# A change to a kernel

A Trainium2 kernel in Tile. Each change is traced through the code before it is run; then its result is given, and at the end why.

## The inputs

From the reference program:

~~~python
kernel_name = 'mk_adj_resnorm_d2_adj_64_36567a'
def setup_inputs(seed: int = 0):
    np.random.seed(seed)
    _w = jnp.asarray
    def _rec_inputs():
        import jax
        import jax.numpy as jnp
        _gk = jax.random.key(seed)
        x = -0.0002928 + 1 * jax.random.normal(jax.random.fold_in(_gk, 1), (8, 2048, 64), jnp.float32)
        _w = (1.0 + jnp.arange(2048, dtype=jnp.float32)) ** -0.5
        _w = _w / _w.mean()
        _pij = jnp.clip(0.00390625 * _w[:, None] * _w[None, :], 0.0, 1.0)
        _a = jax.random.uniform(jax.random.fold_in(_gk, 2), (2048, 2048)) < _pij
        _a = jnp.logical_or(_a, jnp.swapaxes(_a, -1, -2))
        _a = jnp.logical_or(_a, jnp.eye(2048, dtype=bool))
        _af = _a.astype(jnp.float32)
        _af = _af / jnp.maximum(_af.sum(-1, keepdims=True), 1.0)
        adj = _af
        return x, adj
    x, adj = _rec_inputs()
    def _L0_gnn_setup():
        import jax, jax.numpy as jnp
        import numpy as np
        key = jax.random.key(seed)
        ks = jax.random.split(key, 5)
        B, N, IN, OUT, K, D = (32, 2048, 64, 64, 3, 16)
        x = jax.random.normal(ks[0], (B, N, IN), dtype=jnp.float32)
        A = jax.random.uniform(ks[1], (N, N), dtype=jnp.float32)
        A = A / jnp.sum(A, axis=-1, keepdims=True)
        embedding = jax.random.normal(ks[2], (N, D), dtype=jnp.float32) * 0.3
        weight = jax.random.normal(ks[3], (D, K, IN, OUT), dtype=jnp.float32) * 0.1
        bias = jax.random.normal(ks[4], (D, OUT), dtype=jnp.float32) * 0.1
        return {'x': x, 'A': A, 'embedding': embedding, 'weight': weight, 'bias': bias}
    _L0_gnn_all = _L0_gnn_setup()
    _L0_gnn_in = {k: v for k, v in _L0_gnn_all.items() if k in ('embedding', 'weight', 'bias', )}
    del _L0_gnn_all
    def _L1_gnn_setup():
        import jax, jax.numpy as jnp
        import numpy as np
        CHEB_K = 3
        EMBED_DIM = 16
        DIM_IN = 64
        DIM_OUT = 64
        key = jax.random.key(seed)
        k1, k2, k3, k4, k5 = jax.random.split(key, 5)
        B, N, C, D = (32, 2048, DIM_IN, EMBED_DIM)
        x = jax.random.normal(k1, (B, N, C), dtype=jnp.float32)
        node_embeddings = jax.random.normal(k2, (N, D), dtype=jnp.float32)
        lap = jax.random.normal(k3, (N, N), dtype=jnp.float32) / jnp.sqrt(jnp.float32(N))
        weights_pool = jax.random.normal(k4, (D, CHEB_K + 1, C, DIM_OUT), dtype=jnp.float32) * 0.05
        bias_pool = jax.random.normal(k5, (D, DIM_OUT), dtype=jnp.float32) * 0.05
        return {'x': x, 'node_embeddings': node_embeddings, 'lap': lap, 'weights_pool': weights_pool, 'bias_pool': bias_pool}
    _L1_gnn_all = _L1_gnn_setup()
    _L1_gnn_in = {k: v for k, v in _L1_gnn_all.items() if k in ('node_embeddings', 'weights_pool', 'bias_pool', )}
    del _L1_gnn_all
    return {
        "x": x,
        "adj": adj,
        "L0_gnn_embedding": _L0_gnn_in["embedding"],
        "L0_gnn_weight": _L0_gnn_in["weight"],
        "L0_gnn_bias": _L0_gnn_in["bias"],
        "L1_gnn_node_embeddings": _L1_gnn_in["node_embeddings"],
        "L1_gnn_weights_pool": _L1_gnn_in["weights_pool"],
        "L1_gnn_bias_pool": _L1_gnn_in["bias_pool"],
    }
~~~

## The kernel

This version passes the check below.

~~~python
from contextlib import ExitStack
import concourse.bass as bass
import concourse.tile as tile
from concourse import mybir
from concourse.masks import make_identity
from concourse._compat import with_exitstack
F32 = mybir.dt.float32
F32R = mybir.dt.float32r
AF = mybir.ActivationFunctionType
ALU = mybir.AluOpType
AX = mybir.AxisListType
P = 128
N = 2048
B = 8
C = 64
D = 16
NJ = N // P
BC = B * C
NB = 256
NBLK = N // NB
SB = NB // P
BQ = BC // P
GROUPS = NB * B // P
LN_EPS = 1e-5
V0 = C // 2
V1 = C // 4
class Pinned:
    def __init__(self, tc, engine):
        self._tc, self._engine = tc, engine
    def __getattr__(self, name):
        f = getattr(self._engine, name)
        def call(*args, **kwargs):
            return self._tc.keep_in_program_order(f(*args, **kwargs))
        return call
@with_exitstack
def two_graph_layers(ctx: ExitStack, tc: tile.TileContext, x, x_t, adj_b, layers, out):
    nc = tc.nc
    PSUM = bass.MemoryType.PSUM
    pe, dve, act, pool = (Pinned(tc, e) for e in (nc.tensor, nc.vector, nc.scalar, nc.gpsimd))
    sp = Pinned(tc, nc.sync)
    const = ctx.enter_context(tc.tile_pool(name="const", bufs=1))
    feat = ctx.enter_context(tc.tile_pool(name="feat", bufs=1))
    stream = ctx.enter_context(tc.tile_pool(name="stream", bufs=4))
    wgt = ctx.enter_context(tc.tile_pool(name="wgt", bufs=1))
    two = ctx.enter_context(tc.tile_pool(name="two", bufs=2))
    one = ctx.enter_context(tc.tile_pool(name="one", bufs=1))
    four = ctx.enter_context(tc.tile_pool(name="four", bufs=4))
    small = ctx.enter_context(tc.tile_pool(name="small", bufs=2))
    dram = ctx.enter_context(tc.tile_pool(name="dram", bufs=1, space=bass.MemoryType.DRAM))
    ps_acc = ctx.enter_context(tc.tile_pool(name="ps_acc", bufs=2, space=PSUM))
    ps_big = ctx.enter_context(tc.tile_pool(name="ps_big", bufs=2, space=PSUM))
    def heads(t):
        return t.rearrange("p (b c) -> p b c", b=B)
    def big(name):
        return ps_big.tile([P, 2, 512], F32, tag="big", name=name)
    def copy(i, dst, src, scale=None):
        if i % 2:
            act.activation(dst, src, AF.Copy, scale=scale or 1.0)
        elif scale:
            dve.tensor_scalar(dst, src, scale, None, op0=ALU.mult)
        else:
            dve.tensor_copy(dst, src)
    X = [None] * NJ
    U = [None] * NJ
    def new_x(j):
        X[j] = feat.tile([P, BC], F32, tag=f"x{j}", name=f"x{j}")
        return X[j]
    for j in range(NJ):
        act.dma_start(out=new_x(j), in_=x[j * P:(j + 1) * P, :])
    def halves(a, h, lo):
        dve.tensor_copy(h, a)
        dve.tensor_tensor(lo, a, h.bitcast(F32), op=ALU.subtract)
        return h.bitcast(F32), lo.bitcast(F32)
    raw = []
    for li, (emb_t, _, _, bias) in enumerate(layers):
        e = two.tile([P, NB], F32, tag="acc", name="eraw")
        pool.dma_start(out=e, in_=emb_t.rearrange("d (c n) -> (d c) n", c=NBLK))
        b = four.tile([D, C], F32, tag="f2k", name="braw")
        pool.dma_start(out=b, in_=bias)
        raw.append((e, b))
    ident = const.tile([P, P], F32, tag="ident", name="ident")
    make_identity(nc, ident)
    eps = const.tile([P, 1], F32, tag="eps", name="eps")
    nc.vector.memset(eps, LN_EPS)
    mask = const.tile([P, 4], F32, tag="mask", name="mask")
    e01 = [const.tile([P, 2, NB], F32R, tag=f"e01{i}", name=f"e01{i}") for i in range(2)]
    es = [const.tile([P, NB], F32R, tag=f"es{i}", name=f"es{i}") for i in range(2)]
    bst = [const.tile([P, C], F32R, tag=f"bst{i}", name=f"bst{i}") for i in range(2)]
    s1 = const.tile([P, N], F32R, tag="s1", name="s1")
    for t in (*e01, *bst, *es, s1):
        nc.gpsimd.memset(t.bitcast(F32), 0.0)
    cst = const.tile([P, NJ], F32, tag="cst", name="cst")
    inv = const.tile([P, NJ], F32, tag="inv", name="inv")
    estk = []
    for li, (e, b) in enumerate(raw):
        hl = one.tile([P, 2, NB], F32R, tag="sq", name="hl")
        eh = halves(e, hl[:, 0, :], hl[:, 1, :])
        hb = four.tile([D, 2, C], F32R, tag="f2k", name="hb")
        bh = halves(b, hb[:, 0, :], hb[:, 1, :])
        ed = dram.tile([4 * D, N], F32, tag=f"ed{li}", name=f"ed{li}")
        for q in range(4):
            pool.dma_start(out=ed[q * D:(q + 1) * D, :].rearrange("d (c n) -> (d c) n", c=NBLK), in_=eh[q % 2])
            pool.dma_start(out=bst[li][q * D:(q + 1) * D, :].bitcast(F32), in_=bh[q // 2])
        if li == 1:
            for q in range(4):
                pool.dma_start(out=s1[q * D:(q + 1) * D, :].bitcast(F32),
                               in_=ed[(q // 2) * D:(q // 2 + 1) * D, :])
        estk.append(ed)
    dve.tensor_reduce(mask, ident.rearrange("p (q n b) -> p n q b", q=4, n=4), AX.XY, ALU.add)
    wd = {k: [dram.tile([P, 8, P], F32, tag=f"wd{k}{c}", name=f"wd{k[0]}{k[1]}{c}") for c in range(v // 8)]
          for k, v in {(0, 0): V0, (0, 1): V1, (1, 0): V0, (1, 1): V0}.items()}
    raw_weights = {}
    def load_weights(li, kk, c):
        part = slice(8 * c, 8 * c + 8)
        a = one.tile([P, 8, P], F32, tag="wraw", name="wraw")
        act.dma_start(out=a, in_=layers[li][1][kk][:, part, :])
        third = None
        if kk == 0:
            third = one.tile([P, 8, C], F32, tag="wthird", name="wthird")
            act.dma_start(out=third, in_=layers[li][2][:, part, :])
        raw_weights[li, kk, c] = a, third
    def split_weights(li, kk, c):
        a, third = raw_weights.pop((li, kk, c))
        if kk == 0:
            dve.tensor_tensor(a[:, :, 0:C], a[:, :, 0:C], third, op=ALU.subtract)
        s = one.tile([P, 8, P], F32R, tag="wsplit", name="wsplit")
        dve.tensor_copy(s, a)
        for r in (32, 96):
            dve.tensor_tensor(s[r:r + 32, :, :], a[r:r + 32, :, :], s[r:r + 32, :, :].bitcast(F32),
                              op=ALU.subtract)
        pool.dma_start(out=wd[li, kk][c], in_=s.bitcast(F32))
    bxd = {(li, j): dram.tile([NB * B, C], F32, tag=f"bx{li}{j}", name=f"bx{li}{j}")
           for li in range(2) for j in range(NBLK)}
    pd = {(li, j): dram.tile([P, GROUPS * C], F32, tag=f"pd{li}{j}", name=f"pd{li}{j}")
          for li in range(2) for j in range(NBLK)}
    x1d = [dram.tile([NB * B, C], F32, tag=f"x1d{j}", name=f"x1d{j}") for j in range(NBLK)]
    cd = [dram.tile([2, SB, P], F32, tag=f"cd{j}", name=f"cd{j}") for j in range(NBLK)]
    def rows_of(t):
        return t.rearrange("(s p) o -> p s o", p=P)
    class Stage:
        def __init__(self, n, li, kk, j):
            self.n, self.li, self.kk, self.j = n, li, kk, j
            self.half = (li, kk) == (0, 1)
            self.units = C // 2 if self.half else C
            self.e01 = e01[n % 2]
            self.t = None
        def load_e(self):
            queue = pool if self.n == 0 else sp
            cols = slice(self.j * NB, (self.j + 1) * NB)
            for h in range(2):
                queue.dma_start(out=self.e01[64 * h:64 * h + 64, h, :].bitcast(F32), in_=estk[self.li][:, cols])
            if self.half:
                sp.dma_start(out=es[self.j % 2][0:4 * D, :].bitcast(F32), in_=estk[1][:, cols])
            if (self.li, self.kk) == (1, 1):
                self.c = two.tile([P, 2, NB], F32, tag="c", name="c")
                sp.dma_start(out=self.c, in_=cd[self.j].rearrange("k s p -> k (s p)").partition_broadcast(P))
        def load_acc(self):
            self.acc = two.tile([P, GROUPS, C], F32, tag="acc", name="acc")
            if self.kk == 0:
                pool.dma_start(out=self.acc, in_=rows_of(bxd[self.li, self.j]))
            else:
                sp.dma_start(out=self.acc, in_=pd[self.li, self.j].rearrange("p (s o) -> p s o", o=C))
        def features(self):
            if self.t is None:
                self.t = two.tile([P, NB, B], F32, tag="t", name="t")
            return self.t
        def load_xt(self):
            t = self.features()
            sp.dma_start(out=t[0:C, :, :], in_=x_t[:, self.j * NB:(self.j + 1) * NB, :])
        def bias(self):
            ps = big("pb")
            for s in range(SB):
                pe.matmul(ps[:, s, 0:C], self.e01[:, 0, s * P:(s + 1) * P], bst[self.li], start=True, stop=True)
            for s in range(SB):
                j = SB * self.j + s
                bx = four.tile([P, BC], F32, tag="f2k", name="bx")
                dve.tensor_tensor(heads(bx), heads(X[j]), ps[:, s, None, 0:C].to_broadcast([P, B, C]), op=ALU.add)
                rows = bxd[self.li, self.j].rearrange("(n b) o -> n b o", b=B)[s * P:(s + 1) * P]
                pool.dma_start(out=rows, in_=heads(bx))
        def weights(self, g):
            if g % 4 == 0:
                self.ws = two.tile([P, 8, P], F32R, tag="wst", name="wst")
                sp.dma_start(out=self.ws.bitcast(F32), in_=wd[self.li, self.kk][g // 4])
            if g == 0:
                room = wgt.tile([P, NB * C], F32, tag="w", name="w")
                self.room = room[:, NB * self.units:]
                self.w = room[:, 0:NB * self.units].rearrange("p (n o) -> p n o", n=NB)
            ps = big("pw")
            psv = ps.rearrange("p a (u n) -> p (a u) n", n=NB)
            for i in range(4):
                pe.matmul(psv[:, i, :], self.ws[:, 2 * (g % 4) + i // 2, :], self.e01[:, i % 2, :],
                          start=True, stop=True)
            copy(g if not self.half else 1, self.w[:, :, 4 * g:4 * g + 4], psv.rearrange("p u n -> p n u"))
        def apply(self, c):
            ps = big("po")
            s0 = 4 * c
            t = self.t.rearrange("p n b -> p (n b)")
            for s in range(4):
                for q in range(4):
                    n0 = (s0 + s) * 16 + 4 * q
                    rows, nodes = slice(n0 * B, n0 * B + 32), slice(n0, n0 + 4)
                    if self.half:
                        for h in range(2):
                            r = slice(64 * h, 64 * h + 64)
                            pe.matmul(ps[32 * q:32 * q + 32, h, s * P:(s + 1) * P], t[r, rows],
                                      self.w[r, nodes, :].rearrange("p n o -> p (n o)"), start=True, stop=True)
                    else:
                        psv = ps.rearrange("p a (s x) -> p (a s) x", s=2)
                        pe.matmul(psv[32 * q:32 * q + 32, s, :], t[:, rows],
                                  self.w[:, nodes, :].rearrange("p n o -> p (n o)"), start=True, stop=True)
            acc = self.acc[:, s0:s0 + 4, :]
            for i in range(4):
                if self.half:
                    for h in range(2):
                        dst = acc[:, :, 32 * h:32 * h + 32]
                        src = ps[:, h, :].rearrange("p (s n o) -> p s n o", s=4, n=4)[:, :, i, :]
                        dve.scalar_tensor_tensor(dst, src, mask[:, i:i + 1], dst, op0=ALU.mult, op1=ALU.add)
                else:
                    src = ps.rearrange("p a (s n o) -> p (a s) n o", s=2, n=4)[:, :, i, :]
                    dve.scalar_tensor_tensor(acc, src, mask[:, i:i + 1], acc, op0=ALU.mult, op1=ALU.add)
        def post(self, part, s0=0, s1=GROUPS):
            a = self.acc[:, s0:s1, :]
            flat = a.rearrange("p s o -> p (s o)")
            g = s1 - s0
            if self.kk == 0:
                if part == 0:
                    pool.dma_start(out=pd[self.li, self.j], in_=flat)
                return
            if part == 0:
                mean = small.tile([P, GROUPS], F32, tag="mean", name="mean")[:, 0:g]
                dve.tensor_reduce(mean, a, AX.X, ALU.add)
                dve.tensor_scalar(mean, mean, 1.0 / C, None, op0=ALU.mult)
                dve.tensor_tensor(a, a, mean[:, :, None].to_broadcast([P, g, C]), op=ALU.subtract)
                self.sq = one.tile([P, GROUPS, C], F32, tag="sq", name="sq")[:, 0:g, :]
                act.activation(self.sq.rearrange("p s o -> p (s o)"), flat, AF.Square)
            elif part == 1:
                dev = small.tile([P, GROUPS], F32, tag="dev", name="dev")[:, 0:g]
                dve.tensor_reduce(dev, self.sq, AX.X, ALU.add)
                act.activation(dev, dev, AF.Sqrt, bias=eps, scale=1.0 / C)
                self.dev = dev
            else:
                rstd = small.tile([P, GROUPS], F32, tag="rstd", name="rstd")[:, 0:g]
                dve.reciprocal(rstd, self.dev)
                dve.tensor_tensor(a, a, rstd[:, :, None].to_broadcast([P, g, C]), op=ALU.mult)
                if self.li == 1:
                    rows = slice(self.j * NB * B + s0 * P, self.j * NB * B + s1 * P)
                    sp.dma_start(out=rows_of(out[rows, :]), in_=a)
                    return
                pool.dma_start(out=rows_of(x1d[self.j]), in_=a)
                nodes = x1d[self.j].rearrange("(n b) o -> n (b o)", b=B)
                for s in range(SB):
                    pool.dma_start(out=new_x(SB * self.j + s), in_=nodes[s * P:(s + 1) * P, :])
        def turn(self, k, slabs):
            ps = big("pt")
            psv = ps.rearrange("p a (q n) -> p (a q) n", n=P)
            for s in range(SB):
                for q in range(BQ):
                    pe.transpose(psv[:, s * BQ + q, :], slabs[SB * self.j + s][:, q * P:(q + 1) * P], ident)
            t = self.features()
            for s in range(SB):
                for par in range(2):
                    src = psv[64 * par:64 * par + 64, s * BQ:(s + 1) * BQ, :]
                    copy(s, t[64 * k:64 * k + 64, s * P:(s + 1) * P, par::2], src.rearrange("p q n -> p n q"))
        def graph(self):
            if self.kk == 0:
                return [(self.product_u(), self.end_u)]
            v = (self.turned(U, self.adjacency()), self.end_v)
            return [v] if self.li == 0 else [v, (self.turned(X, self.softmax()), self.end_z)]
        def adjacency(self):
            a = None
            for m in range(NJ):
                if m % 4 == 0:
                    a = stream.tile([P, 4, NB], F32, tag="a", name="a")
                    sp.dma_start(out=a, in_=adj_b[self.j][:, m:m + 4, :])
                yield a[:, m % 4, :]
        def softmax(self):
            for m in range(NJ):
                yield self.p[m // 2][:, m % 2, :]
        def product_u(self):
            self.acc_u = ps_acc.tile([P, SB, BC], F32, tag="acc", name="pu")
            for m, a in enumerate(self.adjacency()):
                for s in range(SB):
                    pe.matmul(self.acc_u[:, s, :], a[:, s * P:(s + 1) * P], X[m],
                              start=(m == 0), stop=(m == NJ - 1))
                    yield 2
        def end_u(self):
            for s in range(SB):
                j = SB * self.j + s
                U[j] = feat.tile([P, BC], F32, tag=f"u{j}", name=f"u{j}")
                copy(s, U[j], self.acc_u[:, s, :])
        def turned(self, stationary, moving):
            self.acc_t = ps_acc.tile([P, BQ, NB], F32, tag="acc", name="pv")
            for m, a in enumerate(moving):
                for q in range(BQ):
                    pe.matmul(self.acc_t[:, q, :], stationary[m][:, q * P:(q + 1) * P], a,
                              start=(m == 0 and q % 2 == 0), stop=(m == NJ - 1 and q % 2 == 1))
                    yield 1
        def end_v(self):
            t = self.features()
            for h in range(2 if self.half else 1):
                for par in range(2):
                    src = self.acc_t[64 * par:64 * par + 64, :, :].rearrange("p q n -> p n q")
                    copy(1 - h, t[64 * h:64 * h + 64, :, par::2], src, 2.0)
        def end_z(self):
            t = self.features()
            for par in range(2):
                r = slice(64 * par, 64 * par + 64)
                dve.tensor_tensor(t[64:128, :, par::2], self.acc_t[r, :, :].rearrange("p q n -> p n q"),
                                  self.c[r, 1, :, None].to_broadcast([64, NB, BQ]), op=ALU.mult)
        def scores(self, c):
            ps = big("ps")
            for i in range(2):
                m = 2 * c + i
                pe.matmul(ps[:, 0, i * NB:(i + 1) * NB], s1[:, m * P:(m + 1) * P], self.e01[:, 0, :],
                          start=True, stop=True)
            p = four.tile([P, 2, NB], F32, tag="f2k", name="p")
            dve.scalar_tensor_tensor(p, ps[:, 0, :].rearrange("p (m n) -> p m n", m=2), 0.0,
                                     self.c[:, 0, None, :].to_broadcast([P, 2, NB]),
                                     op0=ALU.max, op1=ALU.subtract)
            act.activation(p.rearrange("p m n -> p (m n)"), p.rearrange("p m n -> p (m n)"), AF.Exp)
            self.p[c] = p
        def scores_of_rows(self, s, h):
            ps = big("pr")
            for i in range(2):
                at = (2 * h + i) * 512
                pe.matmul(ps[:, i, :], es[self.j % 2][:, s * P:(s + 1) * P], s1[:, at:at + 512],
                          start=True, stop=True)
            dve.tensor_scalar(self.room[:, s * N + h * 1024:s * N + (h + 1) * 1024],
                              ps.rearrange("p a x -> p (a x)"), 0.0, None, op0=ALU.max)
        def statistics(self, s):
            j = SB * self.j + s
            r = self.room[:, s * N:(s + 1) * N]
            dve.tensor_reduce(cst[:, j:j + 1], r, AX.X, ALU.max)
            low = small.tile([P, 1], F32, tag="low", name="low")
            dve.tensor_scalar(low, cst[:, j:j + 1], -1.0, None, op0=ALU.mult)
            total = small.tile([P, 1], F32, tag="total", name="total")
            act.activation(r, r, AF.Exp, bias=low, accum_out=total)
            dve.reciprocal(inv[:, j:j + 1], total)
        def store_c(self):
            for k, a in enumerate((cst, inv)):
                pool.dma_start(out=cd[self.j][k].rearrange("s p -> p s"),
                               in_=a[:, SB * self.j:SB * self.j + SB])
    later = [(0, 1, c) for c in range(V1 // 8)] + [(1, k, c) for k in range(2) for c in range(V0 // 8)]
    stages = [Stage(n, n // 16, n // 8 % 2, n % 8) for n in range(32)]
    stages[0].load_e()
    for c in range(V0 // 8):
        load_weights(0, 0, c)
        split_weights(0, 0, c)
    plans = [{} for _ in stages]
    def put(n, i, f, *args):
        plans[n].setdefault(i, []).append((f, args))
    def spread(n, first, last, jobs):
        for i, job in enumerate(jobs):
            put(n, first + (last - first) * i // max(len(jobs) - 1, 1), *job)
    for n, st in enumerate(stages):
        late = n < 24
        weights = [(st.weights, g) for g in range(st.units // 4)]
        if st.half:
            spread(n + 1, 2, 18, weights)
        elif late:
            spread(n + 1, 2, 36, weights)
        else:
            spread(n, 50 if n == 24 else 24, 124, weights)
        if n + 1 < len(stages):
            if st.kk == 0:
                put(n + 1, 4, st.turn, 1, U)
            at = 20 if st.half else 38 if late else 12
            for c in range(4):
                put(n + 1, at + c + (8 * (c // 2) if st.half else 0), st.apply, c)
            for k in range(3):
                put(n + 1, at + (14 if st.half else 6) + 4 * k, st.post, k)
            put(n, 54 if 8 < n < 16 else 44 if n < 25 else 30, stages[n + 1].load_e)
        if st.kk == 0:
            put(*((n, 30) if n else (1, 1)), st.bias)
            if st.li == 0:
                put(n, 20, st.load_xt)
            else:
                put(n, 50, st.turn, 0, X)
        put(*((n, 48) if n else (1, 26)), st.load_acc)
        if st.half:
            for s in range(SB):
                for h in range(2):
                    put(n + 1, 36 + 12 * s + 4 * h, st.scores_of_rows, s, h)
                put(n + 1, 44 + 12 * s, st.statistics, s)
            put(n + 1, 62, st.store_c)
        if (st.li, st.kk) == (1, 1):
            st.p = [None] * 8
            for c in range(8):
                put(n, 40 + 8 * c, st.scores, c)
        if n < len(later):
            put(*((n, 10) if n else (n, 50)), load_weights, *later[n])
            put(n + 1, 0, split_weights, *later[n])
    for n, st in enumerate(stages):
        done = 0
        todo = sorted(plans[n])
        def catch_up():
            while todo and todo[0] <= done:
                for f, args in plans[n][todo.pop(0)]:
                    f(*args)
        for product, end in st.graph():
            for k in product:
                done += k
                catch_up()
            end()
        done = 1000
        catch_up()
    for c in range(4):
        stages[-1].apply(c)
        for k in range(3):
            stages[-1].post(k, 4 * c, 4 * c + 4)
def kernel(x, adj, L0_gnn_embedding, L0_gnn_weight, L0_gnn_bias,
           L1_gnn_node_embeddings, L1_gnn_weights_pool, L1_gnn_bias_pool):
    import numpy as np
    import concourse.bacc as bacc
    from concourse.bass_utils import run_bass_kernel_spmd
    def laid(a, shape, order, flat):
        return np.ascontiguousarray(np.asarray(a).reshape(shape).transpose(order)).reshape(flat)
    def four_times(a):
        return np.ascontiguousarray(np.repeat(a[:, None], 4, axis=1)).reshape(P, *a.shape[2:])
    arrays = {
        "x": laid(x, (B, N, C), (1, 0, 2), (N, BC)),
        "x_t": laid(x, (B, N, C), (2, 1, 0), (C, N, B)),
        "adj_b": laid(adj, (NBLK, NB, NJ, P), (0, 3, 2, 1), (NBLK, P, NJ, NB)),
    }
    for li, (emb, weight, bias) in enumerate((
            (L0_gnn_embedding, L0_gnn_weight, L0_gnn_bias),
            (L1_gnn_node_embeddings, L1_gnn_weights_pool, L1_gnn_bias_pool))):
        weight = np.asarray(weight)
        arrays[f"embt{li}"] = laid(emb, (N, D), (1, 0), (D, N))
        arrays[f"bias{li}"] = laid(bias, (D, C), (0, 1), (D, C))
        arrays[f"w{li}0"] = four_times(laid(weight[:, 0:2], (D, 2, C, V0, 2), (4, 0, 3, 1, 2), (2, D, V0, P)))
        arrays[f"w{li}2"] = four_times(laid(weight[:, 2], (D, C, V0, 2), (3, 0, 2, 1), (2, D, V0, C)))
        if li:
            arrays["w11"] = four_times(laid(weight[:, 2:4], (D, 2, C, V0, 2), (4, 0, 3, 1, 2), (2, D, V0, P)))
        else:
            arrays["w01"] = four_times(laid(weight[:, 2], (D, C, 2, V1, 2), (4, 0, 3, 2, 1), (2, D, V1, P)))
    nc = bacc.Bacc("TRN2", target_bir_lowering=False, num_devices=1, dynamic_dma_scratch_size=4096)
    ap = {name: nc.dram_tensor(f"in_{name}", a.shape, mybir.dt.from_np(a.dtype), kind="ExternalInput").ap()
          for name, a in arrays.items()}
    out = nc.dram_tensor("out", (N * B, C), F32, kind="ExternalOutput").ap()
    layers = [(ap[f"embt{li}"], (ap[f"w{li}0"], ap[f"w{li}1"]), ap[f"w{li}2"], ap[f"bias{li}"])
              for li in range(2)]
    with tile.TileContext(nc) as tc:
        two_graph_layers(tc, ap["x"], ap["x_t"], ap["adj_b"], layers, out)
    r = run_bass_kernel_spmd(nc, [{f"in_{name}": a for name, a in arrays.items()}], core_ids=[0])
    return laid(r.results[0]["out"], (N, B, C), (1, 0, 2), (B, N, C))
~~~

## The check

Each version is built for the chip and then run in the instruction-level simulator with its race detector on. The run must end, and the outputs must be finite and agree with the reference within bounds. A version can fail by a data race, a semaphore race, a deadlock, NaN or inf, wrong values, a read of memory that it has not written, or a refusal by the build. The simulator fills memory that was never written with NaN and refuses most reads of bytes that still belong to an earlier tile. Tile gives a tile its slot at its first write; tiles of one tag take their slots in the order in which the code first writes them, while other ready work may be reordered; a deadlock over slots is found when the kernel is built.

## Change 1, to the kernel above

~~~diff
--- before.py
+++ after.py
@@ -110,20 +110,20 @@
     wd = {k: [dram.tile([P, 8, P], F32, tag=f"wd{k}{c}", name=f"wd{k[0]}{k[1]}{c}") for c in range(v // 8)]
           for k, v in {(0, 0): V0, (0, 1): V1, (1, 0): V0, (1, 1): V0}.items()}
     raw_weights = {}
-    def load_weights(li, kk, c):
+    def load_weights(li, kk, c, room=None):
         part = slice(8 * c, 8 * c + 8)
-        a = one.tile([P, 8, P], F32, tag="wraw", name="wraw")
+        a = room[0] if room else one.tile([P, 8, P], F32, tag="wraw", name="wraw")
         act.dma_start(out=a, in_=layers[li][1][kk][:, part, :])
         third = None
         if kk == 0:
-            third = one.tile([P, 8, C], F32, tag="wthird", name="wthird")
+            third = room[1] if room else one.tile([P, 8, C], F32, tag="wthird", name="wthird")
             act.dma_start(out=third, in_=layers[li][2][:, part, :])
         raw_weights[li, kk, c] = a, third
-    def split_weights(li, kk, c):
+    def split_weights(li, kk, c, room=None):
         a, third = raw_weights.pop((li, kk, c))
         if kk == 0:
             dve.tensor_tensor(a[:, :, 0:C], a[:, :, 0:C], third, op=ALU.subtract)
-        s = one.tile([P, 8, P], F32R, tag="wsplit", name="wsplit")
+        s = room.bitcast(F32R) if room else one.tile([P, 8, P], F32R, tag="wsplit", name="wsplit")
         dve.tensor_copy(s, a)
         for r in (32, 96):
             dve.tensor_tensor(s[r:r + 32, :, :], a[r:r + 32, :, :], s[r:r + 32, :, :].bitcast(F32),
@@ -137,6 +137,23 @@
     cd = [dram.tile([2, SB, P], F32, tag=f"cd{j}", name=f"cd{j}") for j in range(NBLK)]
     def rows_of(t):
         return t.rearrange("(s p) o -> p s o", p=P)
+    class Ahead:
+        def __init__(self, bufs, new, load, order):
+            self.bufs, self.new, self.load = bufs, new, load
+            self.order, self.ready = list(order), []
+        def next(self):
+            while len(self.ready) < self.bufs and self.order:
+                t = self.new()
+                self.load(t, self.order.pop(0))
+                self.ready.append(t)
+            return self.ready.pop(0)
+    adj = Ahead(4, lambda: stream.tile([P, 4, NB], F32, tag="a", name="a"),
+                lambda t, jm: sp.dma_start(out=t, in_=adj_b[jm[0]][:, jm[1]:jm[1] + 4, :]),
+                [(j, m) for _ in range(4) for j in range(NBLK) for m in range(0, NJ, 4)])
+    wst = Ahead(2, lambda: two.tile([P, 8, P], F32R, tag="wst", name="wst"),
+                lambda t, c: sp.dma_start(out=t.bitcast(F32), in_=c),
+                [wd[k][c] for k in ((0, 0), (0, 1), (1, 0), (1, 1)) for _ in range(NBLK)
+                 for c in range((V1 if k == (0, 1) else V0) // 8)])
     class Stage:
         def __init__(self, n, li, kk, j):
             self.n, self.li, self.kk, self.j = n, li, kk, j
@@ -145,15 +162,14 @@
             self.e01 = e01[n % 2]
             self.t = None
         def load_e(self):
-            queue = pool if self.n == 0 else sp
             cols = slice(self.j * NB, (self.j + 1) * NB)
             for h in range(2):
-                queue.dma_start(out=self.e01[64 * h:64 * h + 64, h, :].bitcast(F32), in_=estk[self.li][:, cols])
+                pool.dma_start(out=self.e01[64 * h:64 * h + 64, h, :].bitcast(F32), in_=estk[self.li][:, cols])
             if self.half:
-                sp.dma_start(out=es[self.j % 2][0:4 * D, :].bitcast(F32), in_=estk[1][:, cols])
+                pool.dma_start(out=es[self.j % 2][0:4 * D, :].bitcast(F32), in_=estk[1][:, cols])
             if (self.li, self.kk) == (1, 1):
                 self.c = two.tile([P, 2, NB], F32, tag="c", name="c")
-                sp.dma_start(out=self.c, in_=cd[self.j].rearrange("k s p -> k (s p)").partition_broadcast(P))
+                pool.dma_start(out=self.c, in_=cd[self.j].rearrange("k s p -> k (s p)").partition_broadcast(P))
         def load_acc(self):
             self.acc = two.tile([P, GROUPS, C], F32, tag="acc", name="acc")
             if self.kk == 0:
@@ -179,8 +195,7 @@
                 pool.dma_start(out=rows, in_=heads(bx))
         def weights(self, g):
             if g % 4 == 0:
-                self.ws = two.tile([P, 8, P], F32R, tag="wst", name="wst")
-                sp.dma_start(out=self.ws.bitcast(F32), in_=wd[self.li, self.kk][g // 4])
+                self.ws = wst.next()
             if g == 0:
                 room = wgt.tile([P, NB * C], F32, tag="w", name="w")
                 self.room = room[:, NB * self.units:]
@@ -190,7 +205,7 @@
             for i in range(4):
                 pe.matmul(psv[:, i, :], self.ws[:, 2 * (g % 4) + i // 2, :], self.e01[:, i % 2, :],
                           start=True, stop=True)
-            copy(g if not self.half else 1, self.w[:, :, 4 * g:4 * g + 4], psv.rearrange("p u n -> p n u"))
+            copy(g, self.w[:, :, 4 * g:4 * g + 4], psv.rearrange("p u n -> p n u"))
         def apply(self, c):
             ps = big("po")
             s0 = 4 * c
@@ -231,11 +246,12 @@
                 dve.tensor_reduce(mean, a, AX.X, ALU.add)
                 dve.tensor_scalar(mean, mean, 1.0 / C, None, op0=ALU.mult)
                 dve.tensor_tensor(a, a, mean[:, :, None].to_broadcast([P, g, C]), op=ALU.subtract)
-                self.sq = one.tile([P, GROUPS, C], F32, tag="sq", name="sq")[:, 0:g, :]
-                act.activation(self.sq.rearrange("p s o -> p (s o)"), flat, AF.Square)
+                if s0 == 0:
+                    self.sq = one.tile([P, GROUPS, C], F32, tag="sq", name="sq")
+                act.activation(self.sq[:, s0:s1, :].rearrange("p s o -> p (s o)"), flat, AF.Square)
             elif part == 1:
                 dev = small.tile([P, GROUPS], F32, tag="dev", name="dev")[:, 0:g]
-                dve.tensor_reduce(dev, self.sq, AX.X, ALU.add)
+                dve.tensor_reduce(dev, self.sq[:, s0:s1, :], AX.X, ALU.add)
                 act.activation(dev, dev, AF.Sqrt, bias=eps, scale=1.0 / C)
                 self.dev = dev
             else:
@@ -244,7 +260,7 @@
                 dve.tensor_tensor(a, a, rstd[:, :, None].to_broadcast([P, g, C]), op=ALU.mult)
                 if self.li == 1:
                     rows = slice(self.j * NB * B + s0 * P, self.j * NB * B + s1 * P)
-                    sp.dma_start(out=rows_of(out[rows, :]), in_=a)
+                    (pool if s1 - s0 == GROUPS else sp).dma_start(out=rows_of(out[rows, :]), in_=a)
                     return
                 pool.dma_start(out=rows_of(x1d[self.j]), in_=a)
                 nodes = x1d[self.j].rearrange("(n b) o -> n (b o)", b=B)
@@ -270,8 +286,7 @@
             a = None
             for m in range(NJ):
                 if m % 4 == 0:
-                    a = stream.tile([P, 4, NB], F32, tag="a", name="a")
-                    sp.dma_start(out=a, in_=adj_b[self.j][:, m:m + 4, :])
+                    a = adj.next()
                 yield a[:, m % 4, :]
         def softmax(self):
             for m in range(NJ):
@@ -303,10 +318,12 @@
                     copy(1 - h, t[64 * h:64 * h + 64, :, par::2], src, 2.0)
         def end_z(self):
             t = self.features()
-            for par in range(2):
-                r = slice(64 * par, 64 * par + 64)
-                dve.tensor_tensor(t[64:128, :, par::2], self.acc_t[r, :, :].rearrange("p q n -> p n q"),
-                                  self.c[r, 1, :, None].to_broadcast([64, NB, BQ]), op=ALU.mult)
+            for half in range(SB):
+                n = slice(half * P, half * P + P)
+                for par in range(2):
+                    r = slice(64 * par, 64 * par + 64)
+                    dve.tensor_tensor(t[64:128, n, par::2], self.acc_t[r, :, n].rearrange("p q n -> p n q"),
+                                      self.c[r, 1, n, None].to_broadcast([64, P, BQ]), op=ALU.mult)
         def scores(self, c):
             ps = big("ps")
             for i in range(2):
@@ -343,9 +360,11 @@
     later = [(0, 1, c) for c in range(V1 // 8)] + [(1, k, c) for k in range(2) for c in range(V0 // 8)]
     stages = [Stage(n, n // 16, n // 8 % 2, n % 8) for n in range(32)]
     stages[0].load_e()
+    room = wgt.tile([P, NB * C], F32, tag="w", name="w")[:, 0:V0 // 8 * 2560].rearrange("p (c v x) -> p c v x", v=8, x=320)
     for c in range(V0 // 8):
-        load_weights(0, 0, c)
-        split_weights(0, 0, c)
+        load_weights(0, 0, c, (room[:, c, :, 0:P], room[:, c, :, 2 * P:2 * P + C]))
+    for c in range(V0 // 8):
+        split_weights(0, 0, c, room[:, c, :, P:2 * P])
     plans = [{} for _ in stages]
     def put(n, i, f, *args):
         plans[n].setdefault(i, []).append((f, args))
@@ -355,41 +374,44 @@
     for n, st in enumerate(stages):
         late = n < 24
         weights = [(st.weights, g) for g in range(st.units // 4)]
-        if st.half:
+        if n == 15:
+            spread(n, 44, 62, weights)
+        elif st.half:
             spread(n + 1, 2, 18, weights)
         elif late:
-            spread(n + 1, 2, 36, weights)
+            spread(n + 1, 1, 34, weights)
         else:
-            spread(n, 50 if n == 24 else 24, 124, weights)
+            spread(n, 52 if n == 24 else 28, 124, weights)
         if n + 1 < len(stages):
             if st.kk == 0:
-                put(n + 1, 4, st.turn, 1, U)
-            at = 20 if st.half else 38 if late else 12
+                put(n + 1, 37, st.turn, 1, U)
+            at, gap, posts = (6, 11, 26) if n == 15 else (20, 11, 42) if st.half else (42, 9, 56) if late else (10, 9, 24)
             for c in range(4):
-                put(n + 1, at + c + (8 * (c // 2) if st.half else 0), st.apply, c)
+                put(n + 1, at + gap * (c // 2), st.apply, c)
             for k in range(3):
-                put(n + 1, at + (14 if st.half else 6) + 4 * k, st.post, k)
+                put(n + 1, posts + (3 if late else 4) * k, st.post, k)
             put(n, 54 if 8 < n < 16 else 44 if n < 25 else 30, stages[n + 1].load_e)
         if st.kk == 0:
-            put(*((n, 30) if n else (1, 1)), st.bias)
+            put(*((n, 28) if n else (1, 0)), st.bias)
             if st.li == 0:
                 put(n, 20, st.load_xt)
             else:
-                put(n, 50, st.turn, 0, X)
+                put(n, 47, st.turn, 0, X)
         put(*((n, 48) if n else (1, 26)), st.load_acc)
         if st.half:
+            first = 20 if n == 14 else 36
             for s in range(SB):
                 for h in range(2):
-                    put(n + 1, 36 + 12 * s + 4 * h, st.scores_of_rows, s, h)
-                put(n + 1, 44 + 12 * s, st.statistics, s)
+                    put(n + 1, first + 6 * s + 3 * h, st.scores_of_rows, s, h)
+                put(n + 1, first + 6 + 6 * s, st.statistics, s)
             put(n + 1, 62, st.store_c)
         if (st.li, st.kk) == (1, 1):
             st.p = [None] * 8
             for c in range(8):
                 put(n, 40 + 8 * c, st.scores, c)
-        if n < len(later):
-            put(*((n, 10) if n else (n, 50)), load_weights, *later[n])
-            put(n + 1, 0, split_weights, *later[n])
+        if 1 <= n <= len(later):
+            put(n, 36, load_weights, *later[n - 1])
+            put(n + 1, 0, split_weights, *later[n - 1])
     for n, st in enumerate(stages):
         done = 0
         todo = sorted(plans[n])
@@ -404,10 +426,13 @@
             end()
         done = 1000
         catch_up()
-    for c in range(4):
-        stages[-1].apply(c)
-        for k in range(3):
-            stages[-1].post(k, 4 * c, 4 * c + 4)
+    last = stages[-1]
+    for i in range(4 + 3):
+        if i < 4:
+            last.apply(i)
+        for k in (2, 1, 0):
+            if 0 <= i - 1 - k < 4:
+                last.post(k, 4 * (i - 1 - k), 4 * (i - k))
 def kernel(x, adj, L0_gnn_embedding, L0_gnn_weight, L0_gnn_bias,
            L1_gnn_node_embeddings, L1_gnn_weights_pool, L1_gnn_bias_pool):
     import numpy as np
~~~

### Trace

1. The hunks, in order.
- `load_weights`/`split_weights` take an optional `room` in place of the tags wraw, wthird and wsplit.
- A new class `Ahead` prefetches adjacency tiles (tag a, 4 slots) and weight tiles (tag wst, 2 slots) on the sync queue.
- `load_e` moves to the gpsimd queue.
- `weights` takes `wst.next()`, and half stages alternate copy engines.
- `post` slices one `sq` tile per stage, and whole-stage output stores move to gpsimd.
- `adjacency` uses `adj.next()`.
- `end_z` is cut into two node halves.
- The preamble stages layer 0's (0, 0) weights in a tile of tag w.
- The plan positions of weights, turn, apply, post, bias, row scores, statistics and later loads change.
- The tail becomes a skewed pipeline.

2. Preamble room. `0:V0 // 8 * 2560` is 4*2560 = 10240 of 16384 floats, and c, v, x = 4, 8, 320 gives 10240. Columns 0:128 hold the raw weight, 128:256 the split, 256:320 the third. They are disjoint, and every shape matches its DMA ([P,8,128], [P,8,64]). The F32R bitcast keeps the element size, and only the outer dimensions are strided. `if room` tests a non-empty tuple or an access pattern; no printed line makes the latter false. The vector subtracts read `a` and `s` at the same partitions, 32 and 96, so both inputs start in the same quadrant, as the Trainium skill's Vector page asks. Stage 0's `weights(0)` at plan 1 position 1 is the next w tile, after every room reader has been traced.

3. Adjacency prefetch. Does tile k+3 need a slot still in use? Call 0 loads tiles 0..3 and returns 0. Call 1 loads tile 4, in tile 0's slot, whose matmuls for m=0..3 were issued before the generator asked again. Call k loads k+3 against tile k-1, so four are live. The order list has 4*8*4 = 128 entries; 32 stages make 4 calls each, 128. Stages 24..31 call it once each for v. On the last calls the order is empty and `ready` still holds tiles. Each slot wait is on earlier-written work.

4. Weight prefetch. Call k loads k+1 into the slot of k-1, whose four groups are already issued. Counts: 8*4 + 8*2 + 8*4 + 8*4 = 112; full stages have 16 groups (4 calls), half stages 8 (2 calls). Could a prefetch precede the write of its DRAM tile? `wd[0,1][0]` is fetched at call 31, stage 7's last group block in plan 8; its split runs in plan 2. `later` has 2+8 = 10 items; items 2..5, (1,0), are split in plans 4..7 and items 6..9, (1,1), in plans 8..11. The prefetch of (1,0)[0] comes in plan 15, that of (1,1)[0] in plan 24. Each write comes first, and stages call in index order, stage 15 included.

5. The single w slot. Stage 0..7 and 16..23: weights at 1..34 of the next plan, turn at 37, apply at 42 and 51. Stage 24 writes its w from 52 in plan 24, after stage 23's apply at 51. Stage 25: previous apply at 10 and 19, own weights from 28. Stages 8..13: weights 2..18, apply 20 and 31, row scores 36..45, statistics 42 and 48 in plan n+1, next weights in plan n+2.
Stage 15 writes w in plan 15 from 44. Stage 14 there has weights 2..18, apply 20 and 31, row scores 20, 23, 26, 29, statistics 26 and 32: all before 44. Stage 15's own row scores run in plan 16 at 36..45, with its `room` set; stage 16 starts weights in plan 17. No slot needs a later reader to finish.

6. Embedding buffers. Stage n+1's `load_e` overwrites `e01` of stage n-1. Plan 1 at 44: stage 0's bias at 0 and weights to 34 are done. Plan 15 at 54: stage 14's weights ended at 18, and stage 15 uses the other buffer. Plan 24 at 44: stage 23's weights ended at 34. Plan 25 at 30: stage 24's weights and scores were in plan 24. `es[0]` of stage 14 is read in plan 15, and stage 16 loads no `es`. `cd` is stored at 62 of plans 9..16, read from plan 23 on. The move to another queue changes which DMA waits; Tile still tracks SBUF and DRAM accesses. The Trainium skill's DMA page says queues give no completion order, so this rests on Tile's semaphores, not on the queue.

7. Layer turn. Plan 16's `product_u` reads `X[m]` lazily, at done = 4m. `X[14]` is read at 56 and `X[15]` at 60. Stage 15's posts are at 26, 29, 32, part 2 at 32, after apply at 6 and 17. So both names are replaced before their reads. Old `X[14]` was last read in stage 7's bias and the layer 0 products. Stage 14's X tiles appear in plan 15 at 48.

8. Slots of t and acc. For t, `turn(0, X)` at 47 makes stage n's tile while stage n-1 is applied until 51; stage n-2 finished a plan earlier. Two are live in two slots. `turn(1, U)` at 37 follows `end_u` of the previous plan and precedes apply at 42. For acc, stage n+1's load at 48 and stage n's post to 62 make two; stage n-1's store was earlier. Stage 0's load at 26 in plan 1 follows its bias at 0. Part 0 for kk=0 at 56 follows apply at 51.

9. `end_z`. `acc_t[r,:,n]` gives [64,4,128], rearranged [64,128,4]; the c slice broadcasts to [64,128,4]; `t[64:128,n,par::2]` is [64,128,4]. The two halves cover 256 nodes. One input is PSUM, one SBUF.

10. The tail. i=1: post 0 of chunk 0. i=2: post 1 of chunk 0, post 0 of chunk 1. i=3: post 2 of chunk 0 reads `dev` before post 1 of chunk 1 replaces the name. i=6: post 2 of chunk 3. `sq` is made at s0=0 and its slices 4c:4c+4 are written before being reduced. `dev`, `mean` and `rstd` have two slots. Each chunk of acc is stored after its scaling.

11. Other operands. The half-stage copy on the vector engine reads PSUM and writes SBUF, which the Trainium skill's PSUM page permits. The big tag is still drained by its own block each time: `scores_of_rows`, `bias`, `weights` and `apply` all finish their PSUM reads before the next allocation's turn. Pool sizes do not grow.

12. Weighing. No write-after-need, missing producer or slot cycle emerged. The riskiest new access is the early reuse of w by stage 15 together with stage 16's reads of `X[14]` and `X[15]`; statistics at 32 before weights at 44, and part 2 at 32 before 56, close them. Remaining doubt lies in builder handling of the strided F32R view. The forecast is that the version passes.

Verdict before the run: it passes the check (chance of passing: 87 in 100).

### Result

The version passed the check. It also gave the right result on a Trainium2 chip.

## Why change 1 passed

A near version deadlocked:

~~~text
DeadlockException: Deadlock detected!
Tile wraw_429 (needed by I-430, InstDMACopy from kernel.py::33) is waiting for a slot of tag 'wraw' (without tag= or offset=, a tile's tag is its name) of pool 'one' (bufs=1); all of that tag's slots are held by wraw_388.
Tile pw_476 (needed by I-477, InstMatmult from kernel.py::33) is waiting for a slot of tag 'big' of pool 'ps_big' (bufs=2); all of that tag's slots are held by pw_442, pw_469.
Tile a_557 (needed by I-558, InstDMACopy from kernel.py::33) is waiting for a slot of tag 'a' (without tag= or offset=, a tile's tag is its name) of pool 'stream' (bufs=4); all of that tag's slots are held by a_320, a_335, a_411, a_482.
[cut]
~~~

From that version to this one:

~~~diff
--- before.py
+++ after.py
@@ -410,7 +410,7 @@
             for c in range(8):
                 put(n, 40 + 8 * c, st.scores, c)
-        if n < len(later):
-            put(*((n, 10) if n else (1, 20)), load_weights, *later[n])
-            put(*((n + 1, 0) if n else (1, 60)), split_weights, *later[n])
+        if 1 <= n <= len(later):
+            put(n, 36, load_weights, *later[n - 1])
+            put(n + 1, 0, split_weights, *later[n - 1])
     for n, st in enumerate(stages):
         done = 0
~~~

The place that broke in the near version is tag `wraw` of pool `one`, which has one slot. The passing version keeps one load outstanding: `put(n, 36, load_weights, *later[n - 1])` with `put(n + 1, 0, split_weights, *later[n - 1])`. In plan 2, for instance, position 0 splits `later[0]` and position 36 loads `later[1]`.

In the near version `put(*((n, 10) if n else (1, 20)), load_weights, *later[n])` loads `later[1]` at plan 1 position 10 and `later[0]` at position 20. The split of `later[0]` is at position 60 and that of `later[1]` at plan 2 position 0. The second load needs the slot that only the split of `later[1]` frees. That split follows, in vector program order (`Pinned`), the split of `later[0]`, which reads the second load. This closes a cycle.

The message says `wraw_429` waits on `wraw_388`; likely these are `later[0]` and `later[1]`. The `big` and `a` waits are likely downstream: scalar copies queue behind the stuck scalar DMA, so `pw` tiles stay held and the tensor engine stops using `a`.

The rule comes from the code and the message: a load into a one-slot tag deadlocks when the previous tile's last reader is pinned behind work that needs that load; a load that the code writes after that reader avoids this.

The trace in hindsight. The forecast rested on steps 3, 4, 5 and 7, whose recounted figures hold: 128 adjacency calls, 112 weight calls, `w` rewritten at 44 after statistics at 32, and `X[14]` read at 56 after part 2 at 32. The gap is `wraw`: step 1 names the tag and step 4 gives the plans of the splits, but no step runs load at 36 against split at 0 on its single slot, which is where the near version fails. The pass settles the doubt in step 12 about the strided F32R view.

To carry over. When loads into a one-slot tag are moved between plan positions, list load and split positions in issue order and check that each load comes after the split of the tile before it.
